# First hand-scheduled kernel for two chained cross-attention layers: split-precision float32r matmuls, overlaid SBUF regions, explicit semaphores on five engines

A Trainium2 kernel in raw Bass, reviewed for correctness before it was run.

## The reference

~~~python
import numpy as np
import jax
import jax.numpy as jnp
def _softmax(x, axis=-1):
    return jax.nn.softmax(x, axis=axis)
def _gelu(x):
    return jax.nn.gelu(x, approximate=True)
def _silu(x):
    return jax.nn.silu(x)
def _sigmoid(x):
    return jax.nn.sigmoid(x)
def _layernorm(x, axis=-1, eps=1e-05):
    m = jnp.mean(x, axis=axis, keepdims=True)
    v = jnp.var(x, axis=axis, keepdims=True)
    return (x - m) / jnp.sqrt(v + eps)
def _scatter_add(tgt, idx, src, axis=0):
    return tgt.at[idx].add(src)
def _segment_sum(src, seg, n):
    return jax.ops.segment_sum(src, seg, n)
kernel_name = 'mk_xattn_seq_d2_seqx_r2_06daf4'
def setup_inputs(seed: int=0):
    np.random.seed(seed)
    _w = jnp.asarray
    def _rec_inputs():
        import jax
        import jax.numpy as jnp
        _rk = jax.random.key(seed)
        x = -0.0003929 + 0.9999 * jax.random.normal(jax.random.fold_in(_rk, 1), (8, 512, 1024), jnp.float32)
        _lenS = 512 - jax.random.randint(jax.random.fold_in(_rk, 7), (8,), 0, max(1, 512 // 4) + 1, jnp.int32)
        _lenS2 = 512 - jax.random.randint(jax.random.fold_in(_rk, 8), (8,), 0, max(1, 512 // 4) + 1, jnp.int32)
        _ctx_2048P = jax.random.normal(jax.random.fold_in(_rk, 11), (8, 16, 1024), jnp.float32)
        _ctx_2048c = jax.random.dirichlet(jax.random.fold_in(_rk, 511), 0.3 * jnp.ones((16,), jnp.float32), (8, 512))
        _ctx_2048t = jnp.einsum('bsk,bkd->bsd', _ctx_2048c, _ctx_2048P)
        _ctx_2048t = _ctx_2048t * jax.lax.rsqrt(jnp.mean(jnp.square(_ctx_2048t)) + 1e-12) * 0.953939
        ctx_2048 = 2.81802e-05 + 1.00001 * (_ctx_2048t + 0.3 * jax.random.normal(jax.random.fold_in(_rk, 611), (8, 512, 1024), jnp.float32))
        return (x, ctx_2048)
    x, ctx_2048 = _rec_inputs()
    def _L0_xattn_setup():
        import jax, jax.numpy as jnp
        import numpy as np
        B, C1, C2, N = (8, 512, 512, 1024)
        D = C2 // 8
        key = jax.random.key(seed)
        ks = jax.random.split(key, 8)
        s1 = 1.0 / np.sqrt(C1)
        s2 = 1.0 / np.sqrt(C2)
        return {'x1': jax.random.normal(ks[0], (B, C1, N), jnp.float32), 'x2': jax.random.normal(ks[1], (B, C2, N), jnp.float32), 'Wq': jax.random.uniform(ks[2], (D, C1), jnp.float32, -s1, s1), 'bq': jax.random.uniform(ks[3], (D,), jnp.float32, -s1, s1), 'Wk': jax.random.uniform(ks[4], (D, C2), jnp.float32, -s2, s2), 'bk': jax.random.uniform(ks[5], (D,), jnp.float32, -s2, s2), 'Wv': jax.random.uniform(ks[6], (C1, C2), jnp.float32, -s2, s2), 'bv': jax.random.uniform(ks[7], (C1,), jnp.float32, -s2, s2)}
    _L0_xattn_all = _L0_xattn_setup()
    _L0_xattn_in = {k: v for k, v in _L0_xattn_all.items() if k in ('Wq', 'bq', 'Wk', 'bk', 'Wv', 'bv')}
    del _L0_xattn_all
    def _L1_xattn_setup():
        import jax, jax.numpy as jnp
        import numpy as np
        B, C, CI, N = (16, 512, 256, 1024)
        EPS = 1e-05
        def _conv1x1(w, b, x):
            return jnp.einsum('oc,bcn->bon', w, x) + b[None, :, None]
        key = jax.random.key(seed)
        ks = jax.random.split(key, 14)
        s = 0.02
        return {'x': jax.random.normal(ks[0], (B, C, N), jnp.float32), 'x_2': jax.random.normal(ks[1], (B, C, N), jnp.float32), 'theta_w': jax.random.normal(ks[2], (CI, C), jnp.float32) * s, 'theta_b': jax.random.normal(ks[3], (CI,), jnp.float32) * s, 'phi_w': jax.random.normal(ks[4], (CI, C), jnp.float32) * s, 'phi_b': jax.random.normal(ks[5], (CI,), jnp.float32) * s, 'g_w': jax.random.normal(ks[6], (CI, C), jnp.float32) * s, 'g_b': jax.random.normal(ks[7], (CI,), jnp.float32) * s, 'w_w': jax.random.normal(ks[8], (C, CI), jnp.float32) * s, 'w_b': jax.random.normal(ks[9], (C,), jnp.float32) * s, 'bn_gamma': jax.random.normal(ks[10], (C,), jnp.float32), 'bn_beta': jax.random.normal(ks[11], (C,), jnp.float32), 'bn_mean': jax.random.normal(ks[12], (C,), jnp.float32), 'bn_var': jax.random.uniform(ks[13], (C,), jnp.float32, 0.5, 1.5)}
    _L1_xattn_all = _L1_xattn_setup()
    _L1_xattn_in = {k: v for k, v in _L1_xattn_all.items() if k in ('theta_w', 'theta_b', 'phi_w', 'phi_b', 'g_w', 'g_b', 'w_w', 'w_b', 'bn_gamma', 'bn_beta', 'bn_mean', 'bn_var')}
    del _L1_xattn_all
    return {'x': x, 'ctx_2048': ctx_2048, 'L0_xattn_Wq': _L0_xattn_in['Wq'], 'L0_xattn_bq': _L0_xattn_in['bq'], 'L0_xattn_Wk': _L0_xattn_in['Wk'], 'L0_xattn_bk': _L0_xattn_in['bk'], 'L0_xattn_Wv': _L0_xattn_in['Wv'], 'L0_xattn_bv': _L0_xattn_in['bv'], 'L1_xattn_theta_w': _L1_xattn_in['theta_w'], 'L1_xattn_theta_b': _L1_xattn_in['theta_b'], 'L1_xattn_phi_w': _L1_xattn_in['phi_w'], 'L1_xattn_phi_b': _L1_xattn_in['phi_b'], 'L1_xattn_g_w': _L1_xattn_in['g_w'], 'L1_xattn_g_b': _L1_xattn_in['g_b'], 'L1_xattn_w_w': _L1_xattn_in['w_w'], 'L1_xattn_w_b': _L1_xattn_in['w_b'], 'L1_xattn_bn_gamma': _L1_xattn_in['bn_gamma'], 'L1_xattn_bn_beta': _L1_xattn_in['bn_beta'], 'L1_xattn_bn_mean': _L1_xattn_in['bn_mean'], 'L1_xattn_bn_var': _L1_xattn_in['bn_var']}
def reference(x, ctx_2048, L0_xattn_Wq, L0_xattn_bq, L0_xattn_Wk, L0_xattn_bk, L0_xattn_Wv, L0_xattn_bv, L1_xattn_theta_w, L1_xattn_theta_b, L1_xattn_phi_w, L1_xattn_phi_b, L1_xattn_g_w, L1_xattn_g_b, L1_xattn_w_w, L1_xattn_w_b, L1_xattn_bn_gamma, L1_xattn_bn_beta, L1_xattn_bn_mean, L1_xattn_bn_var):
    import jax
    import jax.numpy as jnp
    def _L0_xattn_ref(x1, x2, Wq, bq, Wk, bk, Wv, bv):
        import jax, jax.numpy as jnp
        import numpy as np
        B, C1, C2, N = (8, 512, 512, 1024)
        D = C2 // 8
        q = jnp.einsum('bcn,dc->bnd', x1, Wq) + bq
        k = jnp.einsum('bcn,dc->bdn', x2, Wk) + bk[:, None]
        v = jnp.einsum('bcn,dc->bdn', x2, Wv) + bv[:, None]
        attn = jax.nn.softmax(jnp.einsum('bnd,bdm->bnm', q, k), axis=2)
        attn_out = jnp.einsum('bcm,bnm->bcn', v, attn)
        return attn_out + x1
    def _L1_xattn_ref(x, x_2, theta_w, theta_b, phi_w, phi_b, g_w, g_b, w_w, w_b, bn_gamma, bn_beta, bn_mean, bn_var):
        import jax, jax.numpy as jnp
        import numpy as np
        B, C, CI, N = (16, 512, 256, 1024)
        EPS = 1e-05
        def _conv1x1(w, b, x):
            return jnp.einsum('oc,bcn->bon', w, x) + b[None, :, None]
        g_x = _conv1x1(g_w, g_b, x_2).transpose(0, 2, 1)
        theta_x = _conv1x1(theta_w, theta_b, x).transpose(0, 2, 1)
        phi_x = _conv1x1(phi_w, phi_b, x_2)
        W = jnp.einsum('bnc,bcm->bnm', theta_x, phi_x) / phi_x.shape[-1]
        y = jnp.einsum('bnm,bmc->bnc', W, g_x).transpose(0, 2, 1)
        wy = _conv1x1(w_w, w_b, y)
        inv_std = jax.lax.rsqrt(bn_var + EPS)
        wy = bn_gamma[None, :, None] * (wy - bn_mean[None, :, None]) * inv_std[None, :, None] + bn_beta[None, :, None]
        return wy + x
    x = _L0_xattn_ref(x, ctx_2048, L0_xattn_Wq, L0_xattn_bq, L0_xattn_Wk, L0_xattn_bk, L0_xattn_Wv, L0_xattn_bv)
    x = _L1_xattn_ref(x, ctx_2048, L1_xattn_theta_w, L1_xattn_theta_b, L1_xattn_phi_w, L1_xattn_phi_b, L1_xattn_g_w, L1_xattn_g_b, L1_xattn_w_w, L1_xattn_w_b, L1_xattn_bn_gamma, L1_xattn_bn_beta, L1_xattn_bn_mean, L1_xattn_bn_var)
    return x
_drawn_inputs = setup_inputs
def setup_inputs(seed=0):
    import zlib
    import numpy as np
    out = dict(_drawn_inputs(seed))
    spreads = {}
    factors = {'L0_xattn_bq': 4.595,
     'L0_xattn_bk': 8.0,
     'L0_xattn_bv': 4.042,
     'L1_xattn_theta_b': 8.0,
     'L1_xattn_phi_b': 8.0,
     'L1_xattn_g_b': 8.0,
     'L1_xattn_w_b': 4.978}
    for name, (base, spread) in spreads.items():
        noise = np.random.default_rng([zlib.crc32(name.encode()), seed]).standard_normal(out[name].shape)
        drawn = base * np.exp(spread * noise) if base else spread * noise
        out[name] = jnp.asarray(drawn.astype(out[name].dtype))
    for name, factor in factors.items():
        out[name] = (out[name] * factor).astype(out[name].dtype)
    return out
~~~

## The kernel

A first version; none has passed the check yet.

The kernel runs the softmax cross-attention and the linear non-local block in one pass over eight batches. Every operand of a large matmul is split into a float32r high part and a residual low part, so two or three fast passes give near-fp32 products. The second layer is reassociated: phi and g collapse to a 256 by 256 matrix, which is folded with the scaled output weights and applied to theta. All compute engines walk one common step list, next-batch loads are staged early, and SBUF regions are shared between tensors whose lives do not meet.

~~~python
import concourse.bass as bass
from concourse import mybir
from contextlib import ExitStack
F = mybir.dt.float32
R = mybir.dt.float32r
ALU = mybir.AluOpType
ACT = mybir.ActivationFunctionType
AX = mybir.AxisListType
NB = 8
C = 512
N = 1024
CI = 256
EPS = 1e-5
HI, LO = 0, 1
PASSES = ((HI, HI), (HI, LO), (LO, HI))
PER = dict(
    k=2, q=2, S=8, T=8, M=8, B=2, g=36,
    t1k=1, t1q=1, khi=1, qhi=1, vhi=8, exp=8, pghi=8, Thi=8, mt1=1, mthi=1, Bhi=2,
    xhi=8, thhi=4, x2hi=4, x1hi=4,
    kf=1, qf=1, klo=2, qlo=1, gf=36, mx=8, rec=8, norm=8, Tlo=8, mtf=1, mtlo=1, Blo=2, x2lo=4, oa=8,
    pglo=8, xlo=8, x1lo=4,
)
G_V, G_PG, G_PV, G_TH, G_WY = 0, 8, 16, 24, 28
W_K, W_Q, W_V, W_PG, W_TH, W_O = range(6)
def batch_steps():
    s = [("k", 0), ("k", 1), ("q", 0), ("q", 1)]
    s += [("v", m) for m in range(8)]
    s += [("S", 0), ("pg", 0), ("pg", 1), ("M", 0), ("S", 1), ("T", 0), ("pg", 2), ("M", 1), ("S", 2), ("pg", 3),
          ("T", 1), ("M", 2), ("pg", 4), ("M", 3), ("S", 3), ("T", 2), ("pg", 5), ("M", 4), ("pg", 6), ("M", 5),
          ("T", 3), ("S", 4), ("pg", 7), ("M", 6), ("T", 4), ("S", 5), ("M", 7)]
    s += [("PV", 0, 0, 0), ("B",), ("PV", 0, 0, 1), ("T", 5), ("S", 6), ("PV", 0, 1, 0), ("PV", 0, 1, 1), ("T", 6),
          ("S", 7), ("PV", 0, 2, 0), ("PV", 0, 2, 1), ("T", 7), ("PV", 0, 3, 0), ("PV", 0, 3, 1)]
    s += [("PV", 1, c, p) for c in range(4) for p in range(2)]
    s += [("x2", 0), ("th", 0, 0), ("x2", 1), ("th", 0, 1), ("x2", 2), ("th", 1, 0), ("x2", 3), ("th", 1, 1)]
    s += [("x1", 0), ("wy", 0, 0), ("x1", 1), ("wy", 0, 1), ("x1", 2), ("wy", 0, 2), ("x1", 3), ("wy", 0, 3)]
    s += [("wy", 1, o) for o in range(4)]
    return s
def start_steps():
    return [("w", W_K), ("x2", 0), ("x2", 1), ("x2", 2), ("x2", 3), ("w", W_Q), ("x1", 0), ("w", W_V),
            ("x1", 1), ("x1", 2), ("x1", 3), ("w", W_PG), ("w", W_TH), ("w", W_O), ("consts",)]
def all_steps():
    out = [(0, s) for s in start_steps()]
    for b in range(NB):
        for s in batch_steps():
            if s[0] in ("x2", "x1"):
                if b + 1 < NB:
                    out.append((b + 1, s))
            else:
                out.append((b, s))
    return out
def xattn_kernel(nc, x, ctx2, wkT, wqT, wvT, wpgT, thT, woT, brow, grow, vrow, cols, out):
    with ExitStack() as stack:
        def sem(name):
            return stack.enter_context(nc.semaphore(name))
        base = 16512
        def at(name, shape, dt, offset):
            return nc.alloc_sbuf_tensor_at(name, shape, dt, offset=offset)
        o = base
        wk = at("wk", [128, 4, 128], R, o); o += 2048
        wq = at("wq", [128, 4, 128], R, o); o += 2048
        wv = at("wv", [128, 2, 4, 512], R, o); o += 16384
        wpg = at("wpg", [128, 2, 4, 512], R, o); o += 16384
        wth = at("wth", [128, 2, 4, 256], R, o); o += 8192
        wo = at("wo", [128, 2, 2, 512], R, o); o += 8192
        br = at("br", [128, 512], F, o); o += 2048
        ident = at("ident", [128, 128], F, o); o += 512
        cl = at("cl", [128, 32], F, o); o += 128
        acol = at("acol", [128, 16], F, o); o += 64
        ecol = at("ecol", [128, 16], F, o); o += 64
        nmax = at("nmax", [128, 8], F, o); o += 32
        rsum = at("rsum", [128, 8], F, o); o += 32
        rec = at("rec", [128, 8], F, o); o += 32
        ra = o; o += 32768
        x1s = at("x1s", [128, 2, 4, 1024], R, ra)
        vT = at("vT", [128, 2, 8, 512], R, ra)
        rb = o; o += 32768
        x2s = at("x2s", [128, 2, 4, 1024], R, rb)
        pt1 = at("pt1", [128, 2, 8, 512], R, rb)
        rc = o; o += 32768
        pt0 = at("pt0", [128, 2, 8, 512], R, rc)
        xms1 = at("xms1", [128, 4, 2, 512], R, rc)
        th = at("th", [128, 2, 2, 1024], R, rc + 16384)
        wv_f = at("wv_f", [128, 4, 512], F, rc)
        wpg_f = at("wpg_f", [128, 4, 512], F, rc + 8192)
        wth_f = at("wth_f", [128, 4, 256], F, rc + 16384)
        wo_f = at("wo_f", [128, 2, 512], F, rc + 20480)
        wk_f = at("wk_f", [128, 4, 64], F, rc + 24576)
        wq_f = at("wq_f", [128, 4, 64], F, rc + 25600)
        gr_f = at("gr_f", [128, 512], F, rc + 26624)
        vr_f = at("vr_f", [128, 512], F, rc + 28672)
        ex_f = at("ex_f", [128, 512], F, rc + 30720)
        rd = o; o += 16384
        xms0 = at("xms0", [128, 4, 2, 512], R, rd)
        pgs = [at(f"pgs{i}", [128, 2, 512], R, rd + 4096 * i) for i in range(2)]
        pgf = [at(f"pgf{i}", [128, 512], F, rd + 8192 + 2048 * i) for i in range(2)]
        mtf = at("mtf", [128, 2, 256], F, rd + 8192)
        mts = at("mts", [128, 2, 2, 256], R, rd + 12288)
        k1 = at("k1", [128, 1024], F, rd)
        kf = at("kf", [128, 1024], F, rd + 4096)
        q1 = at("q1", [128, 1024], F, rd + 8192)
        qf = at("qf", [128, 1024], F, rd + 12288)
        re = o; o += 20480
        st = [at(f"st{i}", [128, 1024], F, re + 4096 * i) for i in range(5)]
        P = [at(f"P{i}", [128, 1024], F, re + 4096 * i) for i in range(2)]
        qs = at("qs", [128, 1024], R, re + 8192)
        khi = at("khi", [128, 1024], R, re + 12288)
        klo = at("klo", [128, 1024], R, re + 16384)
        xr = [at(f"xr{i}", [128, 512], F, o + 2048 * i) for i in range(4)]; o += 8192
        bm = at("bm", [128, 2, 2, 512], R, o); o += 8192
        pS = stack.enter_context(nc.psum_tensor("pS", [128, 2, 512], F))
        pT = stack.enter_context(nc.psum_tensor("pT", [128, 2, 512], F))
        pG = [stack.enter_context(nc.psum_tensor(f"pG{i}", [128, 512], F)) for i in range(2)]
        pM = stack.enter_context(nc.psum_tensor("pM", [128, 2, 512], F))
        sems = {n: sem("s_" + n) for n in PER}
        s_wd = [sem(f"s_wd{i}") for i in range(6)]
        s_cd = sem("s_cd")
        s_whi, s_wlo = sem("s_whi"), sem("s_wlo")
        s_id, s_pw, s_ac, s_wa, s_cst = sem("s_id"), sem("s_pw"), sem("s_ac"), sem("s_wa"), sem("s_cst")
        s_x2d = [sem(f"s_x2d{c}") for c in range(4)]
        s_x1d = [sem(f"s_x1d{c}") for c in range(4)]
        s_xr = [sem(f"s_xr{i}") for i in range(4)]
        s_st = [sem(f"s_st{i}") for i in range(4)]
        def wait(eng, name, b, i=0):
            n = PER[name] * b + i + 1
            if n > 0:
                eng.wait_ge(sems[name], n)
        def done(ins, name):
            ins.then_inc(sems[name], 1)
        def st2(c):
            return st[c]
        def st1(c):
            return st[4] if c == 0 else st[c - 1]
        def xms(h):
            return xms1 if h else xms0
        def pt(h):
            return pt1 if h else pt0
        bv = lambda c: cl[:, c:c + 1]
        thb = lambda k: cl[:, 4 + k:5 + k]
        cst = lambda c: acol[:, 8 + c:9 + c]
        W_RAW = [wk_f, wq_f, wv_f, wpg_f, wth_f, wo_f]
        def w_split(i, part):
            if i == W_K:
                return wk[:, :, 64 * part:64 * part + 64]
            if i == W_Q:
                return wq[:, :, 64 * part:64 * part + 64]
            return [wv, wpg, wth, wo][i - 2][:, part, :, :]
        block = stack.enter_context(nc.Block())
        @block.sync
        def _(eng):
            def load_x2(b, c):
                eng.dma_start(st2(c)[:, :], ctx2[b, 128 * c:128 * c + 128, :]).then_inc(s_x2d[c], 16)
            def load_x1(b, c):
                if c >= 1:
                    wait(eng, "x2lo", b, c - 1)
                eng.dma_start(st1(c)[:, :], x[b, 128 * c:128 * c + 128, :]).then_inc(s_x1d[c], 16)
            def load_xr(b, u):
                if u < 4:
                    if b:
                        eng.wait_ge(s_st[u], 32 * b)
                else:
                    wait(eng, "xlo", b, u - 4)
                h, c = divmod(u, 4)
                eng.dma_start(xr[c][:, :], x[b, 128 * c:128 * c + 128, 512 * h:512 * h + 512]).then_inc(s_xr[c], 16)
            def load_w(i, src):
                eng.dma_start(W_RAW[i][:, :, :], src.rearrange("(c p) n -> p c n", p=128)).then_inc(s_wd[i], 16)
            load_w(W_K, wkT)
            for c in range(4):
                load_x2(0, c)
            load_w(W_Q, wqT)
            load_x1(0, 0)
            load_w(W_V, wvT)
            eng.dma_start(cl[:, 0:28], cols).then_inc(s_cd, 16)
            eng.dma_start(br[:, :], brow.partition_broadcast(128)).then_inc(s_cd, 16)
            eng.dma_start(gr_f[:, :], grow.partition_broadcast(128)).then_inc(s_cd, 16)
            eng.dma_start(vr_f[:, :], vrow.partition_broadcast(128)).then_inc(s_cd, 16)
            for c in range(1, 4):
                load_x1(0, c)
            load_w(W_PG, wpgT)
            load_w(W_TH, thT)
            load_w(W_O, woT)
            for b in range(NB):
                for u in range(7):
                    load_xr(b, u)
                if b + 1 < NB:
                    wait(eng, "T", b, 7)
                    for c in range(4):
                        load_x2(b + 1, c)
                    load_x1(b + 1, 0)
                load_xr(b, 7)
                if b + 1 < NB:
                    for c in range(1, 4):
                        load_x1(b + 1, c)
                for h in range(2):
                    for c in range(4):
                        wait(eng, "oa", b, 4 * h + c)
                        eng.dma_start(out[b, 128 * c:128 * c + 128, 512 * h:512 * h + 512], xr[c][:, :])\
                           .then_inc(s_st[c], 16)
            for c in range(4):
                eng.wait_ge(s_st[c], 32 * NB)
        @block.tensor
        def _(eng):
            mm = eng.matmul
            def g_bank(b, i):
                if 36 * b + i >= 2:
                    wait(eng, "gf", b, i - 2)
                return pG[i % 2][:, :]
            def do_k(b, h):
                eng.wait_ge(s_wlo, W_K + 1)
                if h == 0 and b:
                    wait(eng, "exp", b - 1, 7)
                for c in range(4):
                    wait(eng, "x2lo", b, c)
                    for part in (HI, LO):
                        last = mm(pS[:, h, :], wk[:, c, :], x2s[:, part, c, 512 * h:512 * h + 512],
                                  start=(c == 0 and part == HI), stop=(c == 3 and part == LO))
                done(last, "k")
            def do_q(b, h):
                eng.wait_ge(s_wlo, W_Q + 1)
                if h == 0 and b:
                    wait(eng, "Tlo", b - 1, 7)
                for c in range(4):
                    wait(eng, "x1lo", b, c)
                    for part in (HI, LO):
                        last = mm(pT[:, h, :], wq[:, c, :], x1s[:, part, c, 512 * h:512 * h + 512],
                                  start=(c == 0 and part == HI), stop=(c == 3 and part == LO))
                done(last, "q")
            def from_x2(b, m, i, w):
                bank = g_bank(b, i)
                for c in range(4):
                    for n, (l, r) in enumerate(PASSES):
                        last = mm(bank, x2s[:, l, c, 128 * m:128 * m + 128], w[:, r, c, :],
                                  start=(c == 0 and n == 0), stop=(c == 3 and n == 2))
                done(last, "g")
            def do_v(b, m):
                eng.wait_ge(s_wlo, W_V + 1)
                from_x2(b, m, G_V + m, wv)
            def do_pg(b, j):
                eng.wait_ge(s_wlo, W_PG + 1)
                from_x2(b, j, G_PG + j, wpg)
            def do_S(b, t):
                if t == 0:
                    wait(eng, "klo", b, 1)
                    wait(eng, "qlo", b)
                else:
                    wait(eng, "exp", b, t - 1)
                for h in range(2):
                    mm(pS[:, h, :], qs[:, 128 * t:128 * t + 128], khi[:, 512 * h:512 * h + 512],
                       start=True, stop=False)
                    last = mm(pS[:, h, :], qs[:, 128 * t:128 * t + 128], klo[:, 512 * h:512 * h + 512],
                              start=False, stop=True)
                done(last, "S")
            def do_T(b, t):
                eng.wait_ge(s_id, 2)
                wait(eng, "norm", b, t)
                if t:
                    wait(eng, "Tlo", b, t - 1)
                for m in range(8):
                    last = eng.transpose(pT[:, m // 4, 128 * (m % 4):128 * (m % 4) + 128],
                                         P[t % 2][:, 128 * m:128 * m + 128], ident[:, :])
                done(last, "T")
            def do_M(b, j):
                wait(eng, "pglo", b, j)
                if j == 0 and b:
                    wait(eng, "Blo", b - 1, 1)
                for ct in range(2):
                    for part in (HI, LO):
                        last = mm(pM[:, ct, :], pgs[j % 2][:, part, 256 + 128 * ct:256 + 128 * ct + 128],
                                  pgs[j % 2][:, :, 0:256],
                                  start=(j == 0 and part == HI), stop=(j == 7 and part == LO))
                done(last, "M")
            def do_B(b):
                eng.wait_ge(s_wlo, W_O + 1)
                wait(eng, "mtlo", b)
                for k in range(2):
                    for ct in range(2):
                        for n, (l, r) in enumerate(PASSES):
                            last = mm(pM[:, k, :], mts[:, l, ct, 128 * k:128 * k + 128], wo[:, r, ct, :],
                                      start=(ct == 0 and n == 0), stop=(ct == 1 and n == 2))
                    done(last, "B")
            def do_PV(b, h, c, part):
                i = G_PV + 4 * h + c
                if part == 0:
                    bank = g_bank(b, i)
                    wait(eng, "Tlo", b, 4 * h + 3)
                bank = pG[i % 2][:, :]
                for m in range(4 * part, 4 * part + 4):
                    for n, (l, r) in enumerate(PASSES):
                        last = mm(bank, vT[:, l, m, 128 * c:128 * c + 128], pt(h)[:, r, m, :],
                                  start=(m == 0 and n == 0), stop=(m == 7 and n == 2))
                if part == 1:
                    done(last, "g")
            def do_th(b, h, k):
                eng.wait_ge(s_wlo, W_TH + 1)
                bank = g_bank(b, G_TH + 2 * h + k)
                for c in range(4):
                    wait(eng, "xlo", b, 4 * h + c)
                    for n, (l, r) in enumerate(PASSES):
                        last = mm(bank, wth[:, l, c, 128 * k:128 * k + 128], xms(h)[:, c, r, :],
                                  start=(c == 0 and n == 0), stop=(c == 3 and n == 2))
                done(last, "g")
            def do_wy(b, h, c):
                bank = g_bank(b, G_WY + 4 * h + c)
                wait(eng, "gf", b, G_TH + 2 * h + 1)
                wait(eng, "Blo", b, 1)
                for k in range(2):
                    for n, (l, r) in enumerate(PASSES):
                        last = mm(bank, bm[:, l, k, 128 * c:128 * c + 128], th[:, r, k, 512 * h:512 * h + 512],
                                  start=(k == 0 and n == 0), stop=(k == 1 and n == 2))
                done(last, "g")
            do = dict(k=do_k, q=do_q, v=do_v, S=do_S, pg=do_pg, T=do_T, M=do_M, B=do_B, PV=do_PV, th=do_th, wy=do_wy)
            for b, s in all_steps():
                if s[0] in do:
                    do[s[0]](b, *s[1:])
        @block.scalar
        def _(eng):
            act = eng.activation
            def do_w(b, i):
                if i == W_O:
                    eng.wait_ge(s_wa, 2)
                else:
                    eng.wait_ge(s_wd[i], 16)
                act(w_split(i, HI), W_RAW[i][:, :, :], ACT.Copy).then_inc(s_whi, 1)
            def do_x2(b, c):
                eng.wait_ge(s_x2d[c], 16 * (b + 1))
                if b:
                    wait(eng, "g", b - 1, G_PV + 7)
                done(act(x2s[:, HI, c, :], st2(c)[:, :], ACT.Copy), "x2hi")
            def do_x1(b, c):
                eng.wait_ge(s_x1d[c], 16 * (b + 1))
                if b:
                    wait(eng, "g", b - 1, G_PV + 7)
                done(act(x1s[:, HI, c, :], st1(c)[:, :], ACT.Copy), "x1hi")
            def do_k(b, h):
                if h == 0:
                    return
                wait(eng, "k", b, 1)
                if b:
                    wait(eng, "oa", b - 1, 3)
                done(act(k1[0:64, :], pS[64:128, :, :], ACT.Copy), "t1k")
            def do_q(b, h):
                if h == 0:
                    return
                wait(eng, "q", b, 1)
                done(act(q1[0:64, :], pT[64:128, :, :], ACT.Copy), "t1q")
                wait(eng, "kf", b)
                wait(eng, "x2lo", b, 3)
                act(khi[0:64, :], kf[0:64, :], ACT.Copy)
                done(act(khi[64:128, :], kf[0:64, :], ACT.Copy), "khi")
                wait(eng, "qf", b)
                done(act(qs[0:64, :], qf[0:64, :], ACT.Copy), "qhi")
            def do_v(b, m):
                wait(eng, "g", b, G_V + m)
                done(act(vT[:, HI, m, :], pG[m % 2][:, :], ACT.Copy), "vhi")
            def do_S(b, t):
                wait(eng, "mx", b, t)
                if t >= 2:
                    wait(eng, "T", b, t - 2)
                done(act(P[t % 2][:, :], pS[:, :, :], ACT.Exp, bias=nmax[:, t:t + 1],
                         accum_out=rsum[:, t:t + 1]), "exp")
            def do_pg(b, j):
                wait(eng, "gf", b, G_PG + j)
                if j >= 2:
                    wait(eng, "M", b, j - 2)
                done(act(pgs[j % 2][:, HI, :], pgf[j % 2][:, :], ACT.Copy), "pghi")
            def do_T(b, t):
                wait(eng, "T", b, t)
                if t == 0 and b:
                    wait(eng, "oa", b - 1, 7)
                n = 128 * (t % 4)
                done(act(pt(t // 4)[:, HI, :, n:n + 128], pT[:, :, :].rearrange("p h (m n) -> p (h m) n", n=128),
                         ACT.Copy), "Thi")
            def do_M(b, j):
                if j < 7:
                    return
                wait(eng, "M", b, 7)
                wait(eng, "pglo", b, 7)
                done(act(mtf[:, :, :], pM[:, :, 256:512], ACT.Copy, scale=1.0 / N), "mt1")
                wait(eng, "mtf", b)
                done(act(mts[:, HI, :, :], mtf[:, :, :], ACT.Copy), "mthi")
            def do_B(b):
                for k in range(2):
                    wait(eng, "B", b, k)
                    done(act(bm[:, HI, k, :], pM[:, k, :], ACT.Copy), "Bhi")
            def do_PV(b, h, c, part):
                if part == 0:
                    return
                wait(eng, "gf", b, G_PV + 4 * h + c)
                done(act(xms(h)[:, c, HI, :], xr[c][:, :], ACT.Copy), "xhi")
            def do_th(b, h, k):
                i = G_TH + 2 * h + k
                wait(eng, "g", b, i)
                done(act(th[:, HI, k, 512 * h:512 * h + 512], pG[i % 2][:, :], ACT.Identity, bias=thb(k)), "thhi")
            do = dict(w=do_w, x2=do_x2, x1=do_x1, k=do_k, q=do_q, v=do_v, S=do_S, pg=do_pg, T=do_T, M=do_M, B=do_B,
                      PV=do_PV, th=do_th)
            eng.wait_ge(s_cd, 64)
            for b, s in all_steps():
                if s[0] in do:
                    do[s[0]](b, *s[1:])
        @block.vector
        def _(eng):
            tt = eng.tensor_tensor
            stt = eng.scalar_tensor_tensor
            def do_w(b, i):
                if i == W_O:
                    eng.wait_ge(s_wd[W_O], 16)
                    eng.wait_ge(s_pw, 4)
                    tt(gr_f[:, :], gr_f[:, :], vr_f[:, :], ALU.mult).then_inc(s_ac, 1)
                    tt(acol[:, 0:4], acol[:, 0:4], cl[:, 6:10], ALU.mult).then_inc(s_ac, 1)
                    eng.wait_ge(s_ac, 2)
                    for ct in range(2):
                        tt(wo_f[:, ct, :], wo_f[:, ct, :], gr_f[:, :], ALU.mult).then_inc(s_wa, 1)
                eng.wait_ge(s_whi, i + 1)
                tt(w_split(i, LO), W_RAW[i][:, :, :], w_split(i, HI).bitcast(F), ALU.subtract).then_inc(s_wlo, 1)
            def do_consts(b):
                tt(acol[:, 4:8], cl[:, 22:26], cl[:, 14:18], ALU.subtract).then_inc(s_cst, 1)
                eng.wait_ge(s_cst, 1)
                tt(acol[:, 4:8], acol[:, 4:8], acol[:, 0:4], ALU.mult).then_inc(s_cst, 1)
                eng.wait_ge(s_cst, 2)
                tt(acol[:, 8:12], acol[:, 4:8], cl[:, 10:14], ALU.add).then_inc(s_cst, 1)
                eng.wait_ge(s_cst, 3)
            def do_x2(b, c):
                wait(eng, "x2hi", b, c)
                done(tt(x2s[:, LO, c, :], st2(c)[:, :], x2s[:, HI, c, :].bitcast(F), ALU.subtract), "x2lo")
            def do_k(b, h):
                if h == 0:
                    return
                wait(eng, "t1k", b)
                done(stt(out=kf[0:64, :], in0=pS[0:64, :, :], scalar=cl[0:64, 27:28], in1=k1[0:64, :],
                         op0=ALU.add, op1=ALU.add), "kf")
            def do_q(b, h):
                if h == 0:
                    return
                wait(eng, "t1q", b)
                done(stt(out=qf[0:64, :], in0=pT[0:64, :, :], scalar=cl[0:64, 26:27], in1=q1[0:64, :],
                         op0=ALU.add, op1=ALU.add), "qf")
                wait(eng, "khi", b)
                wait(eng, "x1lo", b, 0)
                done(tt(klo[0:64, :], kf[0:64, :], khi[0:64, :].bitcast(F), ALU.subtract), "klo")
                wait(eng, "klo", b, 0)
                done(eng.tensor_copy(klo[64:128, :], klo[0:64, :].bitcast(F)), "klo")
                wait(eng, "qhi", b)
                done(tt(qs[64:128, :], qf[0:64, :], qs[0:64, :].bitcast(F), ALU.subtract), "qlo")
            def do_v(b, m):
                wait(eng, "vhi", b, m)
                done(tt(vT[:, LO, m, :], pG[m % 2][:, :], vT[:, HI, m, :].bitcast(F), ALU.subtract), "gf")
            def do_S(b, t):
                wait(eng, "S", b, t)
                done(eng.tensor_reduce(nmax[:, t:t + 1], pS[:, :, :], AX.XY, ALU.max, negate=True), "mx")
                wait(eng, "exp", b, t)
                done(eng.reciprocal(rec[:, t:t + 1], rsum[:, t:t + 1]), "rec")
                wait(eng, "rec", b, t)
                done(eng.tensor_scalar(P[t % 2][:, :], P[t % 2][:, :], rec[:, t:t + 1], None, ALU.mult), "norm")
            def do_pg(b, j):
                wait(eng, "g", b, G_PG + j)
                if j >= 2:
                    wait(eng, "pglo", b, j - 2)
                done(tt(pgf[j % 2][:, :], pG[j % 2][:, :], br[:, :], ALU.add), "gf")
            def do_T(b, t):
                wait(eng, "Thi", b, t)
                n = 128 * (t % 4)
                done(tt(pt(t // 4)[:, LO, :, n:n + 128], pT[:, :, :].rearrange("p h (m n) -> p (h m) n", n=128),
                        pt(t // 4)[:, HI, :, n:n + 128].bitcast(F), ALU.subtract), "Tlo")
            def do_M(b, j):
                if j < 7:
                    return
                wait(eng, "mt1", b)
                done(stt(out=mtf[:, :, :], in0=pM[:, :, 0:256], scalar=1.0 / N, in1=mtf[:, :, :],
                         op0=ALU.mult, op1=ALU.add), "mtf")
                wait(eng, "mthi", b)
                done(tt(mts[:, LO, :, :], mtf[:, :, :], mts[:, HI, :, :].bitcast(F), ALU.subtract), "mtlo")
            def do_B(b):
                for k in range(2):
                    wait(eng, "Bhi", b, k)
                    done(tt(bm[:, LO, k, :], pM[:, k, :], bm[:, HI, k, :].bitcast(F), ALU.subtract), "Blo")
            def do_PV(b, h, c, part):
                if part == 0:
                    return
                i = G_PV + 4 * h + c
                wait(eng, "g", b, i)
                eng.wait_ge(s_xr[c], 16 * (2 * b + h + 1))
                done(stt(out=xr[c][:, :], in0=pG[i % 2][:, :], scalar=bv(c), in1=xr[c][:, :],
                         op0=ALU.add, op1=ALU.add), "gf")
            def do_th(b, h, k):
                i = G_TH + 2 * h + k
                wait(eng, "thhi", b, 2 * h + k)
                done(stt(out=th[:, LO, k, 512 * h:512 * h + 512], in0=pG[i % 2][:, :], scalar=thb(k),
                         in1=th[:, HI, k, 512 * h:512 * h + 512].bitcast(F), op0=ALU.add, op1=ALU.subtract), "gf")
            def do_wy(b, h, c):
                i = G_WY + 4 * h + c
                wait(eng, "g", b, i)
                if h == 0:
                    wait(eng, "xlo", b, 4 + c)
                else:
                    eng.wait_ge(s_st[c], 16 * (2 * b + 1))
                done(stt(out=xr[c][:, :], in0=pG[i % 2][:, :], scalar=cst(c), in1=xms(h)[:, c, HI, :].bitcast(F),
                         op0=ALU.add, op1=ALU.add), "gf")
                wait(eng, "gf", b, i)
                done(tt(xr[c][:, :], xr[c][:, :], xms(h)[:, c, LO, :].bitcast(F), ALU.add), "oa")
            do = dict(w=do_w, consts=do_consts, x2=do_x2, k=do_k, q=do_q, v=do_v, S=do_S, pg=do_pg, T=do_T, M=do_M,
                      B=do_B, PV=do_PV, th=do_th, wy=do_wy)
            eng.wait_ge(s_cd, 64)
            for b, s in all_steps():
                if s[0] in do:
                    do[s[0]](b, *s[1:])
        @block.gpsimd
        def _(eng):
            tt = eng.tensor_tensor
            def do_x1(b, c):
                wait(eng, "x1hi", b, c)
                done(tt(x1s[:, LO, c, :], st1(c)[:, :], x1s[:, HI, c, :].bitcast(F), ALU.subtract), "x1lo")
            def do_pg(b, j):
                wait(eng, "pghi", b, j)
                done(tt(pgs[j % 2][:, LO, :], pgf[j % 2][:, :], pgs[j % 2][:, HI, :].bitcast(F), ALU.subtract),
                     "pglo")
            def do_PV(b, h, c, part):
                if part == 0:
                    return
                wait(eng, "xhi", b, 4 * h + c)
                done(tt(xms(h)[:, c, LO, :], xr[c][:, :], xms(h)[:, c, HI, :].bitcast(F), ALU.subtract), "xlo")
            do = dict(x1=do_x1, pg=do_pg, PV=do_PV)
            eng.memset(ident[:, :], 0.0).then_inc(s_id, 1)
            eng.wait_ge(s_id, 1)
            eng.affine_select(out=ident[:, :], in_=ident[:, :], compare_op=ALU.not_equal, fill=1.0, base=0,
                              pattern=[[-1, 128]], channel_multiplier=1).then_inc(s_id, 1)
            eng.memset(ex_f[:, :], -0.5).then_inc(s_id, 1)
            eng.wait_ge(s_cd, 64)
            eng.tensor_scalar(vr_f[:, :], vr_f[:, :], EPS, None, ALU.add).then_inc(s_pw, 1)
            eng.tensor_scalar(ecol[:, 0:4], cl[:, 18:22], EPS, None, ALU.add).then_inc(s_pw, 1)
            eng.wait_ge(s_pw, 2)
            eng.wait_ge(s_id, 3)
            tt(vr_f[:, :], vr_f[:, :], ex_f[:, :], ALU.pow).then_inc(s_pw, 1)
            tt(acol[:, 0:4], ecol[:, 0:4], ex_f[:, 0:4], ALU.pow).then_inc(s_pw, 1)
            for b, s in all_steps():
                if s[0] in do:
                    do[s[0]](b, *s[1:])
def kernel(**inputs):
    import numpy as _np
    import concourse.bacc as _bacc
    from concourse import mybir as _mybir
    from concourse.bass_utils import run_bass_kernel_spmd as _run
    a = {k: _np.asarray(v) for k, v in inputs.items()}
    def columns(v, n):
        return v.reshape(n, 128).T
    laid = {
        "x": a["x"],
        "ctx2": a["ctx_2048"],
        "wkT": a["L0_xattn_Wk"].T,
        "wqT": a["L0_xattn_Wq"].T,
        "wvT": a["L0_xattn_Wv"].T,
        "wpgT": _np.concatenate([a["L1_xattn_phi_w"].T, a["L1_xattn_g_w"].T], axis=1),
        "thT": a["L1_xattn_theta_w"].T,
        "woT": a["L1_xattn_w_w"].T,
        "brow": _np.concatenate([a["L1_xattn_phi_b"], a["L1_xattn_g_b"]]),
        "grow": a["L1_xattn_bn_gamma"],
        "vrow": a["L1_xattn_bn_var"],
        "cols": _np.concatenate(
            [columns(a["L0_xattn_bv"], 4), columns(a["L1_xattn_theta_b"], 2), columns(a["L1_xattn_bn_gamma"], 4),
             columns(a["L1_xattn_bn_beta"], 4), columns(a["L1_xattn_bn_mean"], 4), columns(a["L1_xattn_bn_var"], 4),
             columns(a["L1_xattn_w_b"], 4)]
            + [_np.concatenate([a[n], a[n]]).reshape(128, 1) for n in ("L0_xattn_bq", "L0_xattn_bk")], axis=1),
    }
    nc = _bacc.Bacc("TRN2", target_bir_lowering=False, num_devices=1)
    arrays, args = {}, []
    for name, v in laid.items():
        v = _np.ascontiguousarray(v)
        arrays[f"in_{name}_dram"] = v
        args.append(nc.dram_tensor(f"in_{name}_dram", v.shape, _mybir.dt.from_np(v.dtype), kind="ExternalInput").ap())
    args.append(nc.dram_tensor("out_0_dram", (8, 512, 1024), _mybir.dt.float32, kind="ExternalOutput").ap())
    xattn_kernel(nc, *args)
    r = _run(nc, [arrays], core_ids=[0])
    return r.results[0]["out_0_dram"]
~~~

## The check

The check is the build for the chip, then a run in the instruction-level simulator with its race detector on. The run must end, and the outputs must be finite and agree with the reference within bounds. The ways it can end:

A. it passes
B. a data race: two accesses to the same memory (SBUF, PSUM or DRAM) that nothing orders, a PSUM bank conflict among them
C. a semaphore race: a wait that different increments can meet, or an increment or clear that is not ordered with a wait and can change what the wait sees
D. deadlock or hang: instructions wait on each other for ever, whether the build finds the cycle, the simulator stops, or the run times out
E. NaN or inf turns up in an output or on the way
F. wrong values: finite, but they differ from the reference by more than the check allows
G. a read of memory that was never written or still holds another tile's data, or an access out of bounds
H. the build refuses the kernel: no space, an operand or instruction that the hardware rules do not allow, or a check of the builder such as low-precision accumulation
I. the chip stops the program with an error

## The review, before the run

**Space.** The `at` offsets end at 224224, under the 229376 active bytes per partition, and the base skips the first 16 KiB. `pS`, `pT`, `pG` and `pM` fill exactly eight PSUM banks.

**Counts.** `gf` and `g` each rise 8+8+8+4+8 = 36 times per batch, in index order, matching `g=36`. `klo`, `B`, `Blo` and `Bhi` rise twice; `oa`, `xlo` and `xhi` rise eight times. 36 is even, so `i % 2` stays consistent across batches. `v` step 0 of batch b waits for 36b-1, the release of the previous user of `pG[0]`.

**Semaphore sources.** Each compute semaphore has one producing engine. `s_cd` has four DMAs, and its waiters ask for all 64. `s_xr[c]` and `s_st[c]` never have two transfers in flight. `load_xr` waits `32 * b` or `xlo`, and `wy` with h=1 waits `16 * (2 * b + 1)` before rewriting `xr[c]`.

**Staging region `re`.** Next-batch x2 loads wait `T` of tile 7, which follows the last read of `P`, `qs`, `khi` and `klo`. x1 chunks 1 to 3 wait `x2lo` of c-1. `khi` over `st[3]` waits `x2lo` 3, and `klo` over `st[4]` waits `x1lo` 0. `qs` and `P` follow `q`, which waited on all four `x1lo`.

**Region `rd`.** `k1` waits `oa` 3 of the previous batch, after the last read of `xms0`. `pgs` reuse waits `M` of j-2, and `pgf` reuse waits `pglo` of j-2. `mtf` over `pgf[0]` waits `pglo` 7. `xms0` over `mts` follows ACT's wait on both `B` events.

**Regions `ra`, `rb`, `rc`.** `vT` over `x1s` waits `g`, which follows `q` on PE. `pt1` over `x2s` starts at T 4, after pg 7 on PE. New `x2s` and `x1s` wait `g` at `G_PV + 7`. `pt0` over `xms1` and `th` waits `oa` 7. In batch 0, `pt0` over the raw weights is ordered because `norm` 0 follows every weight split on DVE.

**PSUM.** S waits `exp`, T waits `Tlo`, M waits `Blo`, and q waits the previous `Tlo` 7. ACT and DVE reads of one bank are chained (`vhi`, `thhi`, `mx`, `t1k`). The PV group stays open over B, T and S, but those use other banks, so no start flag clears its written bits; the Trainium skill's PSUM page makes that clearing per bank.

**Same-engine reads after writes.** `rec`, `klo`, `s_cst`, `s_ac`, and `gf` before the second `wy` add are all waited.

**Deadlock.** Every wait points to an earlier step or runs forward inside its own step. S(t) on ACT needs T(t-2), and the list has T0 before S2, T4 before S6 and T5 before S7. pg(j) needs M(j-2), which always precedes it. On sync, `load_xr(b, 7)` sits behind T 7, which precedes PV(1,3). The x1 loads precede the stores but need only `x2lo` 2.

**Layouts and values.** `qs` stacked against duplicated `khi` and `klo` gives all four products. The v bias after PV is valid because the rows of P sum to one. The batch-norm fold into `wo_f` and `acol` matches the reference. Both halves of `wk`, `wq`, `khi`, `klo` and `qs` are written before use.

**Hardware rules.** GpSimd never touches PSUM, and DVE takes one PSUM tensor at most. Paired SBUF inputs start at partition 0 even where the output starts at 64.

**Least trusted.** Builder acceptance is the weakest point. `act(P[t % 2][:, :], pS[:, :, :], ...)` and the `kf` and `qf` operations pair a 1024-wide operand with a 2×512 one. GpSimd `ALU.pow` on two tensors, and the overlaid fixed allocations, also rest on what the builder accepts. The element counts agree in each case.

Chances: A 76%, B 5%, C 2%, D 2%, E 1%, F 3%, G 2%, H 8%, I 1%.

Forecast: A

## The result

The version passed the check.

## Why

The run shows one thing: the version built, ended, raised no race and matched the reference. The reasons below are read from the code. No earlier try and no run with a line removed is shown, so each slip named here is not run.

**Startup order on sync.** ACT, DVE and GpSimd all stop at `eng.wait_ge(s_cd, 64)`; ACT and DVE do so before any step. Sync issues the four `s_cd` loads before `for c in range(1, 4): load_x1(0, c)`, whose first wait is `x2lo` 0 from DVE. Had those loads followed that loop, sync would have waited for DVE, and DVE for loads that sync had not issued.

**`pt1` over `x2s`.** The v and pg matmuls read `x2s`. The list puts `("pg", 7)` ahead of `("T", 4)`, the first transpose whose result goes to `pt1`. PE runs the list in order, and ACT copies only after `wait(eng, "T", b, t)`. With T 7 ahead of pg 7, ACT could have overwritten context data that pg 7 had yet to read.

**Staging region `re`.** `P`, `qs`, `khi` and `klo` lie where the next batch's chunks land. Sync holds the x2 loads and x1 chunk 0 with `wait(eng, "T", b, 7)`. PE reads `khi` and `klo` last in S 7, and `qs` too, all before T 7, which is also the last reader of `P`. x1 chunks 1 to 3 reuse `st[0]` to `st[2]` behind `wait(eng, "x2lo", b, c - 1)`. DVE's `x2lo` follows `x2hi`, so both readers are finished. Waiting on `x2hi` instead would have left DVE's read open.

**Banks of `pG`.** `g_bank` waits `gf` of i-2. For every user DVE makes the last read and raises `gf`. In v and th the ACT read comes first and is chained by `vhi` or `thhi`. There are 8+8+8+4+8 = 36 events per batch. An odd total would have made `i % 2` pick the bank just used, and the i-2 wait would then have guarded the wrong bank.

**Open accumulation groups.** The `pM` groups run from M 0 to M 7, with S, T and pg matmuls between them. These write `pS`, `pT` and `pG`. Inside a PV group only B intervenes, and it writes `pM`. No start flag therefore falls in a bank that holds a partial sum.

**`xr` and the stores.** A second-half load waits `xlo` of the first half. `wy` for h=0 waits `wait(eng, "xlo", b, 4 + c)` before overwriting `xr[c]`. `wy` for h=1 waits `16 * (2 * b + 1)`, the first store of that batch. The next batch's load waits `32 * b`, both stores.

**Values.** The 64 high and 64 low weight columns give a 128-row product whose halves are added in `kf` and `qf`. `qs` against the doubled `khi` and `klo` yields four products. `pM` keeps phi high and phi low side by side, and `mtf` adds them with the 1/1024 scale. Dropping a low part would still give finite values but coarser ones; whether the check would have refused them is not shown.

The evidence does not settle the margin to the tolerance, or which of these waits are redundant.

## On a chip

The simulator pass leaves open how closely the chip's table-based `Exp`, its float32r rounding and GpSimd's `ALU.pow` follow the simulated ones. The Trainium skill's page on ScalarE activation LUTs records `exp` errors of up to 165 ULP measured on trn2 for inputs in [1,2), while the kernel's `Exp` arguments are zero or less; nothing shown measures the other two on a chip. Speed is also open, since no timing is shown.

## The review in hindsight

The forecast was right. The step that decided it was tracing each shared region to its last reader: T 7 for `re`, pg 7 for `x2s`, `G_PV + 7` for `vT` and `pt1`, and `oa` for `rc` and `rd`. The second was counting `g` and `gf` to 36 and checking that the bank parity carries across batches.

One sentence is inaccurate: "The PV group stays open over B, T and S". In `batch_steps` only `("B",)` stands between the two parts of a PV group; every T and S stands outside those pairs. The groups that do stay open over S, T and pg are those in `pM`, and the review did not examine them. The conclusion survives because `pM` has banks of its own.

At least two places went unworked. The deadlock paragraph did not mention that the `s_cd` loads must precede `load_x1(0, 1)` on sync. `do_T` waits `s_id` at 2 while GpSimd makes three increments. Taken alone, that wait relies on GpSimd completing its instructions in order: each core is FIFO, and an instruction completes when all cores have finished. The `norm` wait after it covers the case too: DVE's `W_O` step, which precedes `norm` 0, waits `s_pw` at 4, and GpSimd issues its `pow` operations after waiting `s_id` at 3.

The 8% on a build refusal rested on unfamiliar forms, such as 1024-wide operands paired with 2×512 ones. The build accepted them.

## What to carry to other kernels

When SBUF regions are overlaid by hand, list every reader and writer of the old tensor, find the last one on each compute engine and every DMA, and check that the new writer is ordered, by waits or explicit drains, directly or through a chain, after the completion of each of them. When a loop alternates buffers by index parity, count the events of a whole trip and check that the parity carries over to the next. For each PSUM accumulation group, write down which matmuls run between its first and last pass and which banks they start in, since on trn2 a start flag clears written bits over a whole bank in the partition quadrants it writes.
